# A change to a kernel

A Trainium2 kernel in raw Bass. Each change is traced through the code before it is run; then its result is given, and at the end why.

## The kernel

This version passes the check below. Parts that the changes do not touch are left out, as marked.

~~~python
from contextlib import ExitStack
import numpy as np
import concourse.bass as bass
from concourse import mybir
F32 = mybir.dt.float32
F16 = mybir.dt.float16
BF16 = mybir.dt.bfloat16
ALU = mybir.AluOpType
ACT = mybir.ActivationFunctionType
AX_X = mybir.AxisListType.X
P = 128
BATCH, SEQ, DM = 2, 1024, 256
TOK = BATCH * SEQ
KT = DM // P
HQK, RATIO, HD = 16, 2, 128
HV = HQK * RATIO
CH = 128
NCH = SEQ // CH
UNITS = NCH * RATIO
GU = 8
NG = UNITS // GU
HALVES = HQK * BATCH
TAPS = 4
EPS_LN, EPS_RMS = 1e-5, 1e-6
C_T, C_X = 64.0, 4096.0
BS = 16
NB_ = P // BS
SIZES = [16, 32, 64]
LV = len(SIZES)
NX = 2 * LV
NLO = 4 * (LV - 1)
NT_EV = NLO + 2
SOLVE = 18
NE, FE, FS = 8, 176, 352
PARTS = 3
FALL = NE * FE + FS
FT = -(-FALL // P)
BLK = 512
NBLK = TOK // BLK
TILES = ["k", "q", "v0", "v1"]
TILE_COL = {"q": 0, "k": 1, "v0": 2, "v1": 3}
ORDER = {
    "pe":
        "Ba.0 P.k Bb.0 P.q Bc.0 Ba.1 R.0 R.1 Bb.1 Z.0 Bc.1 P.v0 Ba.2 S.q K.0 K.1 Bb.2 Z.1 Bc.2 KK.0 Ba.3 KK.1 KK.2 "
        "Bb.3 KK.3 Bc.3 P.v1 Ba.4 V.0 V.1 Bb.4 V.2 Bc.4 Z.2 V.3 Ba.5 O.0 Bb.5 Z.3 Bc.5 O.1 Ba.6 Bb.6 X.1.0 Bc.6 "
        "X.1.1 Ba.7 M.1.0 Y.0.1 Bb.7 X.2.0 M.1.1 Bc.7 Y.0.0 X.2.1 M.2.0 O.2 O.3 X.3.0 M.2.1 Y.1.1 X.3.1 M.3.0 Y.1.0 "
        "M.3.1",
    "act":
        "gates Ba.0 P.k Bb.0 P.q conv.k Bc.0 Ba.1 R.0 R.1 Bb.1 Z.0 conv.q decay P.v0 Ba.2 K.0 K.1 Bb.2 conv.v0 Bc.1 "
        "Z.1 Ba.3 KK.0 Bb.3 KK.1 Bc.2 P.v1 KK.2 Bc.3 conv.v1 Ba.4 V.0 V.1 Bb.4 V.2 Z.2 D V.3 Ba.5 Bc.4 Bb.5 KK.3 "
        "O.0 Bc.5 Ba.6 Bb.6 X.1.0 O.1 Bc.6 Z.3 Ba.7 X.1.1 M.1.0 Bb.7 X.2.0 M.1.1 Bc.7 M.2.0 X.2.1 O.2 O.3 X.3.0 "
        "M.2.1 X.3.1 M.3.0 M.3.1",
    "dve":
        "Ba.0 decay conv.k Bc.0 Ba.1 conv.q Be.0 Bc.1 norm_k Ba.2 conv.v0 cols Bc.2 KK.0 Ba.3 KK.1 S.q KK.2 KK.3 "
        "Be.1 Be.2 Bc.3 conv.v1 Ba.4 D Bc.4 Ba.5 Be.3 Be.4 Bc.5 Ba.6 X.1.0 Bc.6 Ba.7 X.1.1 Be.5 M.1.0 X.2.0 Be.6 "
        "Bc.7 M.1.1 Y.0.0 Y.0.1 Be.7 X.2.1 M.2.0 X.3.0 M.2.1 Y.1.1 X.3.1 Y.1.0",
    "pool":
        "Bc.0 norm_k decay Bc.1 KK.0 Bc.2 zero.0 I.0 cols KK.1 KK.2 Bc.3 zero.1 Bc.4 I.1 KK.3 X.1.0 Bc.5 Bc.6 X.1.1 "
        "X.2.0 Bc.7 X.2.1 X.3.0 X.3.1",
}
def half_order(engine):
    return [tuple(int(part) if part.isdigit() else part for part in word.split(".")) for word in ORDER[engine].split()]
STAGE_B = {"Ba", "Bb", "Bc", "Be", "Z", "O", "Y"}
def bank_fills(step):
    return {"P": [(*step, 0), (*step, 1)], "R": [step], "V": [step], "KK": [step], "K": [step],
            "Z": [step], "O": [step], "Y": [step]}.get(step[0], [])
class Half:
    def __init__(self, r, b, a=True, bb=True):
        self.r, self.b, self.a, self.bb = r, b, a, bb
        self.pa, self.pb = (b + 1) % 2, b % 2
        self.later = b >= 0
        fills = [f for s in self.steps("pe") for f in bank_fills(s)]
        self.fill = {f: i for i, f in enumerate(fills)}
        self.per_bank = sum(len(bank_fills(s)) for s in half_order("pe")) // 2
        self.bank_base = sum(len(bank_fills(s)) for s in half_order("pe") if s[0] not in STAGE_B) // 2
    def steps(self, engine):
        return [s for s in half_order(engine) if (self.bb if s[0] in STAGE_B else self.a)]
    def A(self, per, k):
        return self.r * (2 * per) + ((self.b + 1) * per + k)
    def B(self, per, k):
        return self.r * (2 * per) + (self.b * per + k)
    def before(self):
        return self.r * 2 + (self.b + 1)
    def loads_a(self, per):
        return self.r * per + ((self.b + 1) // 2 + 1) * per
    def loads_b(self, per):
        return self.r * per + (self.b // 2 + 1) * per
    def bank(self, fill):
        return self.fill[fill] % 2
    def latest(self, fills, own=None):
        every = [*fills, own] if own else fills
        return [f for f in fills
                if not any(self.fill[f] < self.fill[g] and self.bank(f) == self.bank(g) for g in every)]
    def nth(self, fill):
        i = self.fill[fill] // 2 + 1
        if not self.later:
            return i
        return self.r * (2 * self.per_bank) + (self.bank_base + self.b * self.per_bank + i)
def blocks(t, s, g, part, odd):
    cols = t[:, part, g * GU:(g + 1) * GU, :]
    return cols.rearrange("p u (q two e) -> p u q two e", two=2, e=s)[:, :, :, odd, :]
def build(nc, d_x, d_wqkv, d_wz, d_wo, d_conv, d_wba, d_dt, d_alog, d_norm, d_c, d_wmod,
          d_gate, d_wg, d_wu, d_wd, d_cst, d_lmask, d_ipat, d_expert, d_lower, out):
    rows_dram = nc.dram_tensor("gate_rows", (HALVES, UNITS * CH), F32).ap()
    cols_dram = nc.dram_tensor("gate_columns", (HALVES, P, 2, UNITS), F32).ap()
    n_dram = nc.dram_tensor("n_rows", (UNITS, P + 1, P), F32).ap()
    t_dram = nc.dram_tensor("block_inverses", (2, 2, UNITS, NB_, BS, BS), F16).ap()
    with ExitStack() as keep:
        def sb(name, shape, dt=F32, ctx=keep):
            return ctx.enter_context(nc.sbuf_tensor(name, shape, dt))
        def sem(name):
            return keep.enter_context(nc.semaphore(name))
# ... lines 113 to 117 left out
        def layernorm_sems(tag):
            return {k: sem(f"{tag}_{k}") for k in
                    ("mean", "xc", "sq", "var", "ve", "sd", "newton", "diag", "wide", "xn", "h")}
# ... lines 121 to 137 left out
        def ln_act(act, s, xc, xc_sq, small):
            for n in range(NBLK):
                act.wait_ge(s["xc"], n + 1)
                nc.scalar.activation(xc_sq[:, :, n * BLK:(n + 1) * BLK], xc[:, :, n * BLK:(n + 1) * BLK],
                                     ACT.Square).then_inc(s["sq"], 1)
            act.wait_ge(s["ve"], 1)
            nc.scalar.activation(small[:, 1], small[:, 0], ACT.Sqrt).then_inc(s["sd"], 1)
        def ln_dve(dve, s, src, xc, diag, small, ps_mean, ps_var, shift, scale):
            for n in range(NBLK):
                dve.wait_ge(s["mean"], n + 1)
                nc.vector.tensor_tensor(xc[:, :, n * BLK:(n + 1) * BLK], src[:, :, n * BLK:(n + 1) * BLK],
                                        ps_mean[:, n, :].unsqueeze(1).to_broadcast([P, KT, BLK]),
                                        ALU.subtract).then_inc(s["xc"], 1)
            ve, sd = small[:, 0], small[:, 1]
            dve.wait_ge(s["var"], 1)
# ... lines 153 to 164 left out
            for t in range(TOK // P):
                ins = nc.vector.tensor_scalar(diag[:, t * P:(t + 1) * P], ident, small[:, 1, t:t + 1], None, ALU.mult)
                if t % (BLK // P) == BLK // P - 1:
                    ins.then_inc(s["diag"], 1)
            for n in range(NBLK):
                dve.wait_ge(s["wide"], n + 1)
# ... lines 171 to 200 left out
        with ExitStack() as c1:
# ... lines 202 to 213 left out
            NT = TOK // P
# ... lines 215 to 226 left out
            psA = c1.enter_context(nc.psum_tensor("psA1", [P, 4, BLK], F32))
            psB = c1.enter_context(nc.psum_tensor("psB1", [P, 4, BLK], F32))
# ... lines 229 to 275 left out
            def _(act):
                act.wait_ge(s_loadc, 32)
                nc.scalar.activation(scT[:], cT[:], ACT.Silu).then_inc(s_silu, 1)
                ln_act(act, s_ln, xc, xsq, small)
                act.wait_ge(s_load, 64)
                nc.scalar.activation(eA[:], alog[:], ACT.Exp).then_inc(s_eA, 1)
                act.wait_ge(s_chain, 3)
                nc.scalar.activation(uu[:], ab[:], ACT.Exp, scale=-1.0).then_inc(s_u, 1)
                for b in range(BATCH):
                    ps = psA[:, b, :].rearrange("p (c y k h) -> p c y k h", c=NCH, y=2, h=RATIO)
                    nc.scalar.activation(pack_v[:, b, 1], ps[:, :, 0], ACT.Sigmoid).then_inc(s_beta, 1)
            @block.gpsimd
            def _(pool):
                nc.gpsimd.memset(neghalf[:], -0.5).then_inc(s_half, 1)
                nc.gpsimd.memset(accT[:], 0.0).then_inc(s_half, 1)
            @block.vector
            def _(dve):
                dve.wait_ge(s_mod, 1)
                steps = [0]
                def link(ins):
                    steps[0] += 1
                    ins.then_inc(s_link, 1)
                    dve.wait_ge(s_link, steps[0])
                link(nc.vector.tensor_copy(mod[:].rearrange("p m k b -> p (m k b)"), psB[:, 0, 0:6 * KT * BATCH]))
                for m in (1, 4):
                    link(nc.vector.tensor_scalar(mod[:, m], mod[:, m], 1.0, None, ALU.add))
                for i, m in enumerate((2, 5)):
                    link(nc.vector.tensor_scalar(gneg[:, 0], mod[:, m], -1.0, None, ALU.mult))
                    link(nc.vector.tensor_tensor(gneg[:, 1], mod[:, m], gneg[:, 0], ALU.max))
                    link(nc.vector.tensor_scalar(gneg[:, 0], mod[:, m], 0.0, 2.0, ALU.is_ge, ALU.mult))
                    link(nc.vector.tensor_scalar(gneg[:, 0], gneg[:, 0], -1.0, None, ALU.add))
                    link(nc.vector.scalar_tensor_tensor(mod[:, m], gneg[:, 1], 0.25, gneg[:, 0], ALU.max, ALU.mult))
# ... lines 308 to 312 left out
                count = [0]
                def step(ins):
                    count[0] += 1
                    ins.then_inc(s_chain, 1)
                    dve.wait_ge(s_chain, count[0])
                a_ps = psA[:, 0:2, :].rearrange("p b (c y h) -> p (b c) y h", c=NCH, y=2)[:, :, 1, :]
# ... lines 319 to 343 left out
                    nc.vector.tensor_copy(rows[:, q, :], psA[:, q, 0:P]).then_inc(s_rowsv, 1)
        s_init = sem("constants_set")
        s_mask = sem("masks_loaded")
        s_alone = sem("waits_alone")
        half_done = {e: sem(f"half_done_{e}") for e in ("pe", "act", "dve", "pool")}
        ld_w = [sem(f"weights_loaded{i}") for i in range(2)]
        ld_zo = [sem(f"zo_loaded{i}") for i in range(2)]
        ld_gb = sem("rows_loaded")
        full = [sem(f"bank{i}_full") for i in range(2)]
        free = [sem(f"bank{i}_free") for i in range(2)]
        s_conv = sem("conv_steps")
        s_silu2 = sem("silu_done")
        s_sqr = sem("squares_ready")
        s_col = sem("col_steps")
        s_colp = sem("col_pool_steps")
        s_exp = sem("exp_done")
        s_diff = sem("diff_ready")
        s_dec = sem("decay_ready")
        s_slc = sem("slc_ready")
        s_kn = sem("norm_k_steps")
        s_kp = sem("norm_k_root")
        s_nh = sem("n_high")
        s_nl = sem("n_low")
        s_xi = sem("xf_identity")
        s_xh = sem("xi_high")
        s_xl = sem("xi_low")
        s_tlo = sem("t_low")
        s_att = sem("att_ready")
        s_qsum = sem("q_sums")
        s_msq = sem("msq_ready")
        s_ttf = sem("tt_summed")
        s_nscaled = sem("n_scaled")
        s_nst = sem("n_stored")
        s_nblk = sem("blocks_gathered")
        s_solve = sem("block_solve_steps")
        s_wh = sem("block_inverse_split")
        s_wt = sem("block_inverse_transposed")
# ... lines 381 to 400 left out
        with ExitStack() as c2:
            def sb2(name, shape, dt=F32):
                return sb(name, shape, dt, ctx=c2)
            qk = [sb2(f"qk{i}", [P, 2, SEQ]) for i in range(2)]
            ktok = [sb2(f"ktok{i}", [P, NCH, HD]) for i in range(2)]
            vs = [sb2(f"vs{i}", [P, NCH, RATIO, HD]) for i in range(2)]
            TT = [sb2(f"TT{i}", [P, UNITS, P]) for i in range(2)]
            att = [sb2(f"att{i}", [P, UNITS, P]) for i in range(2)]
            Tw = sb2("Tw", [P, UNITS, P])
            T16 = Tw[:].bitcast(F16).rearrange("p u i -> p (u i)").rearrange("p (z u i) -> p z u i", z=2, i=P)
            N16 = sb2("N16", [P, 2, UNITS, P], F16)
            XI = [sb2(f"XI{i}", [P, 2, GU, P], F16) for i in range(LV)]
            gb = sb2("gb", [P, UNITS, P])
            raw = [sb2(f"raw{i}", [P, TAPS - 1 + SEQ]) for i in range(2)]
            vT = sb2("vT", [P, RATIO, SEQ])
            TT16 = vT[:].bitcast(F16).rearrange("p r (u i) -> p r u i", i=P)
            XF = [raw[g][:, 4:4 + GU * 64].rearrange("p (u i) -> p u i", u=GU) for g in range(NG)]
            sqr = [N16[:, g].bitcast(F32).rearrange("p u i -> p (u i)") for g in range(2)]
            NB = sb2("NB", [P, BS * BS])
            W = sb2("W", [P, BS * BS])
            PR = sb2("PR", [P, 512])
            XR = sb2("XR", [P, 64])
            WH = sb2("WH", [P, 2, 2, BS, BS], F16)
            def square(t, offset, *dims):
                return bass.AP(t[:].tensor, t[:].offset + offset, [t[:].ap[0], *[list(d) for d in dims]])
            zs = [sb2(f"zs{i}", [P, 2, RATIO * HD]) for i in range(2)]
            onT = sb2("onT", [P, RATIO, BLK])
            wq = [sb2(f"wq{i}", [P, KT, 4 * HD]) for i in range(2)]
            wz = [sb2(f"wz{i}", [P, KT, RATIO * HD]) for i in range(2)]
            wo = [sb2(f"wo{i}", [P, RATIO, DM]) for i in range(2)]
            cw = [sb2(f"cw{i}", [P, 4, TAPS]) for i in range(2)]
            col = [sb2(f"col{i}", [P, 2, UNITS]) for i in range(2)]
            lmask = sb2("lmask", [P, LV, 64], mybir.dt.uint8)
            ones = sb2("ones", [P, 1])
            ipat = sb2("ipat", [P, LV, 64], F16)
            expo = sb2("expo", [P, NCH])
            msq = sb2("msq", [P, NCH])
            pw = sb2("pw", [P, NCH])
            ssk = sb2("ssk", [P, NCH])
            rk = sb2("rk", [P, NCH])
            nsc = sb2("nsc", [P, UNITS])
            sc = [sb2(f"sc{i}", [P, UNITS]) for i in range(2)]
            slc = [sb2(f"slc{i}", [P, UNITS]) for i in range(2)]
            eg = [sb2(f"eg{i}", [P, UNITS]) for i in range(2)]
            neg = [sb2(f"neg{i}", [P, UNITS]) for i in range(2)]
            egl = [sb2(f"egl{i}", [P, UNITS]) for i in range(2)]
            rq = [sb2(f"rq{i}", [P, NCH]) for i in range(2)]
            rq2 = [sb2(f"rq2{i}", [P, NCH]) for i in range(2)]
            S = sb2("S", [P, RATIO * HD])
            R = sb2("R", [P, RATIO * HD])
# ... lines 451 to 457 left out
            def ps2(name):
                return c2.enter_context(nc.psum_tensor(name, [P, BLK], F32))
# ... lines 460 to 463 left out
            def run_halves(eng, name, step, first=None):
                def one(h):
                    for s in h.steps(name):
                        step(h, s)
                    eng.drain().then_inc(half_done[name], 1)
                one(Half(0, -1, bb=False))
                with eng.Fori(0, HALVES // 2 - 1) as r:
                    one(Half(r, 0))
                    one(Half(r, 1))
                one(Half(HALVES // 2 - 1, 0))
                one(Half(HALVES // 2 - 1, 1, a=False))
            def constants(eng):
                eng.wait_ge(s_init, 7 + 2 * LV)
            def waited_alone(eng):
                eng.sem_inc(s_alone, 1)
            @block.sync
            def _(sp):
# ... lines 481 to 484 left out
                def blocks_step(h):
                    for i in range(4):
                        sp.wait_ge(s_nscaled, h.A(4, i + 1))
                        sp.dma_start(n_dram[4 * i:4 * i + 4, 0:P, :].rearrange("u j i -> j u i"),
                                     gb[:, 4 * i:4 * i + 4, :]).then_inc(s_nst, 16)
                    sp.wait_ge(s_nst, h.A(64, 64))
                    sp.dma_start(NB[:].rearrange("p (k r) -> p k r", r=BS),
                                 bass.AP(n_dram.tensor, 0, [[BS * P + BS, UNITS * NB_], [P, BS], [1, BS]])
                                 ).then_inc(s_nblk, 16)
                    sp.wait_ge(s_wh, h.A(2, 2))
# ... lines 495 to 497 left out
                    for y_, (t, stored, landed) in enumerate(((T16, s_tst, s_t16), (TT16, s_ttst, s_tt16))):
                        sp.wait_ge(s_zero, h.A(2, y_ + 1))
                        waited_alone(sp)
                        sp.wait_ge(stored, h.A(16, 16))
                        for k in range(NB_):
# ... lines 503 to 505 left out
                for kh, b in ((0, 0), (0, 1)):
                    sp.dma_start(wq[b][:], d_wqkv[kh]).then_inc(ld_w[b], 16)
                    sp.dma_start(cw[b][:], d_conv[kh]).then_inc(ld_w[b], 16)
                    sp.dma_start(col[b][:], cols_dram[BATCH * kh + b]).then_inc(ld_w[b], 16)
                    if b == 0:
                        sp.dma_start(gb[:].rearrange("p u t -> p (u t)"),
# ... lines 512 to 544 left out
            def _(pe):
                mm = nc.tensor.matmul
                def fill(h, f):
                    i = h.bank(f)
                    if h.later or h.nth(f) > 1:
                        pe.wait_ge(free[i], h.nth(f) - 1)
                    return pp[i], full[i]
                def step(h, s):
# ... lines 553 to 623 left out
                    elif kind == "M":
# ... lines 625 to 629 left out
                        if x or h.later:
                            pe.wait_ge(s_tlo, h.A(NLO, min(2 * x, NLO)))
                            if x in (0, NX - 1):
                                pe.wait_ge(s_tev, h.A(NT_EV, 2 * x - (x == NX - 1)))
                        size = SIZES[l - 1]
                        xi = XI[l - 1]
                        def product(half, k, z, t):
                            for u in range(GU):
                                cols = slice(u * 64, (u + 1) * 64)
                                flags = dict(start=(k == 0 and u == 0), stop=(k == 2 and u == GU - 1))
                                if half == 0:
                                    last = mm(ta[:, cols], TT16[:, t, g * GU + u, :], blocks(xi, size, 0, z, 0)[:, u],
                                              **flags)
                                else:
                                    last = mm(tb[:, cols], xi[:, z, u, :], blocks(TT16, size, g, t, 1)[:, u], **flags)
                            return last
# ... lines 646 to 680 left out
                    elif kind == "Z":
                        ps, done = fill(h, s)
                        if s[1] == 0:
                            pe.wait_ge(ld_zo[b], h.loads_b(32))
# ... lines 685 to 690 left out
                    elif kind == "O":
                        ps, done = fill(h, s)
                        pe.wait_ge(s_on, h.B(8, 2 * s[1] + 2))
                        for r in range(RATIO):
# ... lines 695 to 698 left out
                    elif kind == "Y":
                        ps, done = fill(h, s)
                        for f in h.latest([("O", 2 * s[1]), ("O", 2 * s[1] + 1)], own=s):
                            pe.wait_ge(free[h.bank(f)], h.nth(f))
# ... lines 703 to 710 left out
            def _(act):
                def content(h, f):
                    act.wait_ge(full[h.bank(f)], h.nth(f))
                    return pp[h.bank(f)], free[h.bank(f)]
                def step(h, s):
                    kind, a, b = s[0], h.pa, h.pb
                    if kind == "P":
# ... lines 718 to 727 left out
                        for hf in range(2):
                            ps, done = content(h, (*s, hf))
                            at = TAPS - 1 + hf * BLK
                            nc.scalar.activation(raw[i % 2][:, at:at + BLK], ps[:], ACT.Copy).then_inc(done, 1)
                    elif kind == "conv":
                        i = TILES.index(s[1])
                        act.wait_ge(s_conv, h.A(16, 4 * i + 4))
                        t = {"k": qk[a][:, 1, :], "q": qk[a][:, 0, :], "v0": vT[:, 0, :], "v1": vT[:, 1, :]}[s[1]]
                        nc.scalar.activation(t, t, ACT.Silu).then_inc(s_silu2, 1)
                        if i == 1:
                            if h.later:
                                act.wait_ge(half_done["pe"], h.before())
                            act.wait_ge(s_silu2, h.A(4, 2))
                            nc.scalar.activation(sqr[1], t, ACT.Square).then_inc(s_sqr, 1)
                    elif kind == "gates":
                        act.wait_ge(ld_gb, h.A(16, 16))
                        act.wait_ge(ld_w[a], h.loads_a(48))
                        if h.later:
                            act.wait_ge(half_done["dve"], h.before())
                        nc.scalar.activation(egl[a][:], gb[:, :, CH - 1], ACT.Exp).then_inc(s_exp, 1)
                        nc.scalar.activation(eg[a][:], col[a][:, 0, :], ACT.Exp).then_inc(s_exp, 1)
                    elif kind == "decay":
                        for g in range(NG):
                            act.wait_ge(s_diff, h.A(2, g + 1))
                            t = gb[:, g * GU:(g + 1) * GU, :]
                            nc.scalar.activation(t, t, ACT.Exp).then_inc(s_exp, 1)
                    elif kind == "R":
                        ps, done = content(h, s)
                        if h.later:
                            act.wait_ge(half_done["pe"], h.before())
                        nc.scalar.activation(ktok[a][:, 4 * s[1]:4 * s[1] + 4, :].rearrange("p c d -> p (c d)"),
                                             ps[:], ACT.Copy).then_inc(done, 1)
                        if s[1] == 1:
                            for f in h.latest([("R", 0), ("R", 1)]):
                                act.wait_ge(free[h.bank(f)], h.nth(f))
                            nc.scalar.activation(sqr[0], ktok[a][:].rearrange("p c d -> p (c d)"),
                                                 ACT.Square).then_inc(s_sqr, 1)
                    elif kind == "K":
                        ps, done = content(h, s)
                        nc.scalar.activation(qk[a][:, 1, s[1] * BLK:(s[1] + 1) * BLK], ps[:],
                                             ACT.Copy).then_inc(done, 1)
                    elif kind == "V":
                        ps, done = content(h, s)
                        if h.later:
                            act.wait_ge(half_done["dve"], h.before())
                        nc.scalar.activation(vs[a][:, 2 * s[1]:2 * s[1] + 2].rearrange("p c r d -> p (c r d)"), ps[:],
                                             ACT.Copy).then_inc(done, 1)
                    elif kind == "KK":
                        act.wait_ge(free[h.bank(s)], h.nth(s))
                        if h.later:
# ... lines 778 to 780 left out
                        us = slice(4 * s[1], 4 * s[1] + 4)
                        nc.scalar.activation(N16[:, 0, us, :], gb[:, us, :], ACT.Copy).then_inc(s_nh, 1)
                    elif kind == "D":
                        act.wait_ge(s_wh, h.A(2, 2))
                        nc.scalar.activation(WH[:, 1], WH[:, 0].rearrange("p z r c -> p z c r"),
                                             ACT.Copy).then_inc(s_wt, 1)
                    elif kind == "X":
                        _, l, g = s
                        x = (l - 1) * NG + g
                        size = SIZES[l - 1]
                        act.wait_ge(s_xcp, h.A(NX, x + 1))
                        if g == 1:
                            act.wait_ge(s_tfull, h.A(NT_EV, min(2 * x, NT_EV - 1)))
                        nc.scalar.activation(blocks(XI[l - 1], size, 0, 0, 0),
                                             XF[g].rearrange("p u (q e) -> p u q e", e=size),
                                             ACT.Copy).then_inc(s_xh, 1)
                    elif kind == "M":
                        _, l, g = s
                        x = (l - 1) * NG + g
                        size = SIZES[l - 1]
                        split = lambda t: t[:].rearrange("p (u q e) -> p u q e", u=GU, e=size)
                        if l < LV:
                            for i, (ps, t) in enumerate(((ta, T16), (tb, TT16))):
                                act.wait_ge(s_tfull, h.A(NT_EV, 2 * x + i + 1))
                                nc.scalar.activation(blocks(t, size, g, 0, i), split(ps), ACT.Copy,
                                                     scale=1.0 / C_X).then_inc(s_tev, 1)
                        else:
                            act.wait_ge(s_tfull, h.A(NT_EV, 2 * x + 1 - g))
                            if h.later:
                                act.wait_ge(half_done["pe"], h.before())
                            nc.scalar.activation(TT[a][:, g * GU:(g + 1) * GU, 64:],
                                                 tb[:].rearrange("p (u e) -> p u e", u=GU), ACT.Copy,
                                                 scale=1.0 / C_X).then_inc(s_tev, 1)
                    elif kind == "Ba":
                        c = s[1]
                        if c == 0:
# ... lines 817 to 820 left out
                        for r in range(RATIO):
                            last = nc.scalar.activation(t1[c % 2][:, r * HD:(r + 1) * HD],
                                                        bk[:, 256 + r * HD:256 + (r + 1) * HD], ACT.Copy,
                                                        scale=eg[b][:, 2 * c + r:2 * c + r + 1])
                        last.then_inc(s_bkfree, 1)
                    elif kind == "Bb":
# ... lines 827 to 832 left out
                        last.then_inc(s_y, 1)
                    elif kind == "Bc":
                        c = s[1]
                        act.wait_ge(s_o, h.B(8, c + 1))
# ... lines 837 to 846 left out
                    elif kind == "O":
# ... lines 848 to 852 left out
                        nc.scalar.activation(onT[:, :, (i % 2) * 256:(i % 2) * 256 + 256],
                                             ps[:].rearrange("p (r n) -> p r n", r=RATIO), ACT.Copy,
                                             scale=normw[:, 0:1]).then_inc(done, 1)
                run_halves(act, "act", step)
            @block.vector
            def _(dve):
                v = nc.vector
                def content(h, f):
                    dve.wait_ge(full[h.bank(f)], h.nth(f))
                    return pp[h.bank(f)], free[h.bank(f)]
                def written(h, f):
                    dve.wait_ge(free[h.bank(f)], h.nth(f))
                def step(h, s):
                    kind, a, b = s[0], h.pa, h.pb
                    if kind == "conv":
                        i = TILES.index(s[1])
                        for hf in range(2):
                            written(h, ("P", s[1], hf))
                        t = {"k": qk[a][:, 1, :], "q": qk[a][:, 0, :], "v0": vT[:, 0, :], "v1": vT[:, 1, :]}[s[1]]
                        w = cw[a][:, TILE_COL[s[1]], :]
                        if i == 0:
# ... lines 874 to 885 left out
                    elif kind == "S":
                        dve.wait_ge(s_qsum, h.A(1, 1))
                        v.tensor_scalar(msq[:], tx[0][:, 0:NCH], 1.0 / HD, EPS_RMS, ALU.mult,
                                        ALU.add).then_inc(s_msq, 1)
                    elif kind == "norm_k":
                        dve.wait_ge(s_sqr, h.A(2, 2))
                        v.tensor_reduce(ssk[:], sqr[0].rearrange("p (c d) -> p c d", d=HD), AX_X,
                                        ALU.add).then_inc(s_kn, 1)
                        dve.wait_ge(s_kn, h.A(3, 1))
                        v.tensor_scalar(ssk[:], ssk[:], HD * EPS_RMS, None, ALU.add).then_inc(s_kn, 1)
                        dve.wait_ge(s_kp, h.A(1, 1))
                        v.tensor_tensor(ktok[a][:], ktok[a][:], rk[:].unsqueeze(2).to_broadcast([P, NCH, HD]),
                                        ALU.mult).then_inc(s_kn, 1)
                    elif kind == "cols":
                        if h.later:
                            dve.wait_ge(half_done["act"], h.before())
                        dve.wait_ge(s_dec, h.A(2, 2))
                        v.tensor_scalar(sc[a][:], col[a][:, 1, :], 1.0 / C_T, None, ALU.mult).then_inc(s_col, 1)
                        v.tensor_scalar(nsc[:], col[a][:, 1, :], -C_T, None, ALU.mult).then_inc(s_col, 1)
                        v.scalar_tensor_tensor(slc[a][:], col[a][:, 1, :], 1.0 / C_T, gb[:, :, CH - 1], ALU.mult,
                                               ALU.mult).then_inc(s_col, 1)
                        v.tensor_scalar(neg[a][:], eg[a][:], -1.0, None, ALU.mult).then_inc(s_col, 1)
                    elif kind == "decay":
                        dve.wait_ge(s_exp, h.A(4, 1))
                        for u in range(UNITS):
                            ins = v.tensor_scalar(gb[:, u, :], gb[:, u, :], col[a][:, 0, u:u + 1], 0.0, ALU.subtract,
                                                  ALU.min)
                            if u % GU == GU - 1:
                                ins.then_inc(s_diff, 1)
                    elif kind == "KK":
                        ps, done = content(h, s)
                        i = s[1]
                        dve.wait_ge(s_dec, h.A(2, i // 2 + 1))
                        if i == 0:
                            dve.wait_ge(s_col, h.A(4, 4))
                        pv = ps[:].rearrange("p (j m i) -> p j m i", j=2, m=2)
                        grp = lambda t: t[:, 4 * i:4 * i + 4, :].rearrange("p (j r) i -> p j r i", r=RATIO)
                        v.tensor_tensor(grp(att[a]), pv[:, :, 0, :].unsqueeze(2).to_broadcast([P, 2, RATIO, P]),
                                        grp(gb), ALU.mult).then_inc(s_att, 1)
                        dve.wait_ge(s_att, h.A(4, i + 1))
                        for u in range(4 * i, 4 * i + 4):
                            last = v.scalar_tensor_tensor(gb[:, u, :], pv[:, (u - 4 * i) // 2, 1, :], nsc[:, u:u + 1],
                                                          gb[:, u, :], ALU.mult, ALU.mult)
                        last.then_inc(done, 1)
                        written(h, s)
                        dve.sem_inc(s_nscaled, 1)
                    elif kind == "D":
# ... lines 933 to 986 left out
                        v.scalar_tensor_tensor(WH[:, 0, 1], w3, C_T, WH[:, 0, 0], ALU.mult,
                                               ALU.subtract).then_inc(s_wh, 1)
                    elif kind == "X":
                        _, l, g = s
# ... lines 991 to 993 left out
                        dve.wait_ge(s_xfull, h.A(NX, x + 1))
                        waited_alone(dve)
                        v.copy_predicated(
                            XF[g], lmask[:, l - 1, :].unsqueeze(1).to_broadcast([P, GU, 64]),
                            tx[g][:].rearrange("p (u e) -> p u e", u=GU)).then_inc(s_xcp, 1)
                    elif kind == "M" and s[1] < LV:
                        _, l, g = s
                        x = (l - 1) * NG + g
                        size = SIZES[l - 1]
                        split = lambda t: t[:].rearrange("p (u q e) -> p u q e", u=GU, e=size)
                        for ps, t, odd in ((ta, T16, 0), (tb, TT16, 1)):
                            dve.wait_ge(s_tev, h.A(NT_EV, 2 * x + odd + 1))
                            v.scalar_tensor_tensor(blocks(t, size, g, 1, odd), split(ps), 1.0 / C_X,
                                                   blocks(t, size, g, 0, odd), ALU.mult,
                                                   ALU.subtract).then_inc(s_tlo, 1)
                    elif kind == "Ba":
                        c = s[1]
                        dve.wait_ge(s_afull, h.B(8, c + 1))
# ... lines 1012 to 1015 left out
                        last.then_inc(s_r, 1)
                    elif kind == "Bc":
                        c = s[1]
                        dve.wait_ge(s_cfull, h.B(8, c + 1))
# ... lines 1020 to 1033 left out
                        v.tensor_tensor(o[c % 2][:], t1[c % 2][:], bo[:, 0:256], ALU.add).then_inc(s_o, 1)
                    elif kind == "Be":
                        c = s[1]
                        written(h, ("Z", c // 2))
# ... lines 1038 to 1054 left out
                for i in range(2):
                    v.memset(raw[i][:, 0:TAPS - 1], 0.0).then_inc(s_init, 1)
                v.memset(ones[:], 1.0).then_inc(s_init, 1)
                v.memset(expo[:], -0.5).then_inc(s_init, 1)
                v.memset(msq[:], 0.0).then_inc(s_bkfree, 1)
                dve.wait_ge(s_mask, 32)
                v.memset(W[:], 0.0).then_inc(s_solve, 1)
                dve.wait_ge(s_solve, 1)
                v.memset(square(W, 0, (BS + 1, BS)), 1.0).then_inc(s_init, 1)
                v.tensor_copy(lmask[:].rearrange("p l c -> p (l c)"),
                              Tw[:].bitcast(mybir.dt.uint32).rearrange("p u i -> p (u i)")[:, 0:LV * 64]
                              ).then_inc(s_init, 1)
                v.tensor_copy(ipat[:].rearrange("p l c -> p (l c)"),
                              Tw[:].rearrange("p u i -> p (u i)")[:, 512:512 + LV * 64]).then_inc(s_init, 1)
                for i in range(LV):
                    v.tensor_scalar(XI[i][:, 0], ident.unsqueeze(1).to_broadcast([P, GU, P]), C_X, None,
                                    ALU.mult).then_inc(s_init, 1)
                    v.memset(XI[i][:, 1], 0.0).then_inc(s_init, 1)
                constants(dve)
                run_halves(dve, "dve", step)
            @block.gpsimd
            def _(pool):
                g_ = nc.gpsimd
                def step(h, s):
                    kind, a, b = s[0], h.pa, h.pb
                    if kind == "norm_k":
                        pool.wait_ge(s_kn, h.A(3, 2))
                        g_.tensor_tensor(rk[:], ssk[:], expo[:], ALU.pow).then_inc(s_kp, 1)
                    elif kind == "decay":
                        for g in range(NG):
                            pool.wait_ge(s_exp, h.A(4, 3 + g))
                            t = gb[:, g * GU:(g + 1) * GU, :]
                            waited_alone(pool)
                            g_.affine_select(out=t, in_=t, compare_op=ALU.is_ge, fill=0.0, base=0,
                                             pattern=[[0, GU], [1, P]], channel_multiplier=-1).then_inc(s_dec, 1)
                    elif kind == "cols":
                        pool.wait_ge(s_msq, h.A(1, 1))
                        g_.tensor_tensor(pw[:], msq[:], expo[:], ALU.pow).then_inc(s_colp, 1)
                        pool.wait_ge(s_colp, h.A(3, 1))
                        waited_alone(pool)
                        g_.tensor_scalar(rq[a][:], pw[:], 1.0 / HD, None, ALU.mult).then_inc(s_colp, 1)
                        pool.wait_ge(s_colp, h.A(3, 2))
                        g_.tensor_tensor(rq2[a][:], rq[a][:], rq[a][:], ALU.mult).then_inc(s_colp, 1)
                    elif kind == "KK":
                        pool.wait_ge(s_nh, h.A(4, s[1] + 1))
                        us = slice(4 * s[1], 4 * s[1] + 4)
                        g_.tensor_tensor(N16[:, 1, us, :], gb[:, us, :], N16[:, 0, us, :],
                                         ALU.subtract).then_inc(s_nl, 1)
                    elif kind == "zero":
                        if s[1] == 0:
                            if h.later:
                                pool.wait_ge(half_done["pe"], h.before())
                                pool.wait_ge(half_done["dve"], h.before())
                            t = Tw[:].rearrange("p u i -> p (u i)")
                        else:
                            f = ("V", 3)
                            pool.wait_ge(full[h.bank(f)], h.nth(f))
                            t = vT[:].rearrange("p r n -> p (r n)")
                        waited_alone(pool)
                        g_.memset(t, 0.0).then_inc(s_zero, 1)
                    elif kind == "I":
                        g = s[1]
                        pool.wait_ge(s_conv, h.A(16, 16))
                        waited_alone(pool)
                        g_.tensor_copy(XF[g], ipat[:, 0, :].unsqueeze(1).to_broadcast([P, GU, 64])).then_inc(s_xi, 1)
                    elif kind == "X":
                        _, l, g = s
                        x = (l - 1) * NG + g
                        size = SIZES[l - 1]
                        pool.wait_ge(s_xh, h.A(NX, x + 1))
                        g_.tensor_tensor(blocks(XI[l - 1], size, 0, 1, 0),
                                         XF[g].rearrange("p u (q e) -> p u q e", e=size),
                                         blocks(XI[l - 1], size, 0, 0, 0), ALU.subtract).then_inc(s_xl, 1)
                        if l < LV:
                            pool.wait_ge(s_xl, h.A(NX, x + 1))
                            waited_alone(pool)
                            g_.tensor_copy(XF[g], ipat[:, l, :].unsqueeze(1).to_broadcast([P, GU, 64])
                                           ).then_inc(s_xi, 1)
                        if l == LV:
                            us = slice(g * GU, (g + 1) * GU)
                            pool.wait_ge(s_tlo, h.A(NLO, NLO - 2 + 2 * g))
                            if h.later:
                                pool.wait_ge(half_done["pe"], h.before())
                            g_.tensor_tensor(TT[a][:, us, 0:64], TT16[:, 0, us, 0:64], TT16[:, 1, us, 0:64],
                                             ALU.add).then_inc(s_ttf, 1)
                    elif kind == "Bc":
                        c = s[1]
                        pool.wait_ge(s_osq, h.B(8, c + 1))
                        if c >= 2:
                            pool.wait_ge(s_on, h.B(8, c - 1))
                        f = ff[c % 2]
                        waited_alone(pool)
                        g_.tensor_scalar(f[:, 0], oss[c % 2][:], rq2[b][:, c:c + 1], float(HD * EPS_RMS),
                                         ALU.mult, ALU.add).then_inc(s_f, 1)
                        pool.wait_ge(s_f, h.B(24, 3 * c + 1))
                        g_.tensor_tensor(f[:, 1], f[:, 0], neghalf[:, 0:RATIO], ALU.pow).then_inc(s_f, 1)
                        pool.wait_ge(s_f, h.B(24, 3 * c + 2))
                        waited_alone(pool)
                        g_.tensor_scalar(f[:, 2], f[:, 1], rq[b][:, c:c + 1], float(np.sqrt(HD)), ALU.mult,
                                         ALU.mult).then_inc(s_f, 1)
                constants(pool)
                run_halves(pool, "pool", step)
        mid.close()
        s_ld3 = sem("expert_loads")
        s_ldx3 = sem("x_reloaded")
        s_ln2 = layernorm_sems("ln2")
        s_x1 = sem("x1_ready")
        s_lg = sem("logits")
        s_rt = sem("router_steps")
        s_re = sem("router_exp")
        s_ct = sem("combine_transposed")
        s_ex = sem("experts_cast")
        s_cv = sem("combine_copied")
        s_gu = sem("hidden_products")
        s_sg = sem("silu_gate")
        s_g3 = sem("gated_steps")
        s_y3 = sem("block_products")
        s_out = sem("block_done")
        s_st = sem("stores")
        NT = TOK // P
        with ExitStack() as c3:
# ... lines 1176 to 1202 left out
            psA = c3.enter_context(nc.psum_tensor("psA3", [P, 4, BLK], F32))
            psB = c3.enter_context(nc.psum_tensor("psB3", [P, 4, BLK], F32))
# ... lines 1205 to 1207 left out
            PAIRS = SEQ // BLK
            @block.sync
            def _(sp):
                for dst, src in ((x3[:], d_x), (means[:], d_cst[:, 3])):
                    sp.dma_start(dst, src).then_inc(s_ldx3, 16)
                for dst, src in ((wgate[:], d_gate), (expert[:], d_expert), (lower[:], d_lower), (wg[:], d_wg),
                                 (wu[:], d_wu), (wd[:], d_wd)):
                    sp.dma_start(dst, src).then_inc(s_ld3, 16)
                for r in range(PAIRS):
                    for b in range(BATCH):
                        sp.wait_ge(s_out, KT * (r * BATCH + b + 2))
                        at = b * SEQ + r * BLK
                        sp.dma_start(out[:, :, at:at + BLK], xc[:, :, at:at + BLK]).then_inc(s_st, 16)
                sp.wait_ge(s_st, 16 * NBLK)
# ... lines 1222 to 1264 left out
            def _(act):
                ln_act(act, s_ln2, xc, xsq, small)
                act.wait_ge(s_ld3, 16 * 6)
                nc.scalar.activation(expert16[:], expert[:], ACT.Copy).then_inc(s_ex, 1)
                act.wait_ge(s_rt, 3)
                nc.scalar.activation(pr[:], lg[:], ACT.Exp).then_inc(s_re, 1)
                with act.Fori(0, PAIRS) as r:
                    for b in range(BATCH):
# ... lines 1273 to 1278 left out
            def _(dve):
# ... lines 1280 to 1290 left out
                count = [0]
                def step(ins):
                    count[0] += 1
                    ins.then_inc(s_rt, 1)
                    dve.wait_ge(s_rt, count[0])
                per_e = lambda t: t[:].unsqueeze(2).to_broadcast([P, NT, NE])
# ... lines 1297 to 1338 left out
def kernel(L0_attn_x, L0_attn_W_qkvz, L0_attn_W_ba, L0_attn_conv_w, L0_attn_dt_bias, L0_attn_A_log, L0_attn_norm_w,
# ... lines 1340 to 1344 left out
    def by_channel(w):
        return c(np.asarray(w).T.reshape(KT, P, -1).transpose(1, 0, 2))
# ... lines 1347 to 1349 left out
    conv = np.asarray(L0_attn_conv_w)
# ... lines 1351 to 1357 left out
    def features(routed, shared):
        return np.concatenate([routed.reshape(NE * FE, DM), shared, np.zeros((pad, DM), routed.dtype)])
# ... lines 1360 to 1362 left out
    cols = np.arange(64)
# ... lines 1364 to 1368 left out
    experts = (expert_of[None, :] == np.tile(np.arange(NE + 1), PARTS)[:, None]).astype(np.float32)
# ... lines 1370 to 1382 left out
    args = [nc.dram_tensor(f"in_{k}", a.shape, mybir.dt.from_np(a.dtype), kind="ExternalInput").ap()
            for k, a in arrays.items()]
    out = nc.dram_tensor("out_dram", (P, KT, TOK), F32, kind="ExternalOutput").ap()
# ... lines 1386 to 1390 left out
~~~

## The check

Each version is built for the chip and then run in the instruction-level simulator with its race detector on. The run must end, and the outputs must be finite and agree with the reference within bounds. A version can fail by a data race, a semaphore race, a deadlock, NaN or inf, wrong values, a read of memory that it has not written, or a refusal by the build. The simulator fills memory that was never written with NaN and refuses most reads of bytes that still belong to an earlier tile. The race detector takes semaphore waits and drains, with what follows from them, as order. Queue order serves between TensorE's matmuls and transposes, except in the row-tile case below; on another engine it does not order a compute instruction's write after an earlier compute instruction's read, whatever the distance. It also counts as data races, when nothing orders them, two engines on one PSUM bank and 32-partition quadrant, reads included; two matmuls from different row tiles of one tiling mode into one bank and quadrant; and two Pool instructions in which different Q7 cores both read or both write the same 16 partitions, the cores being counted from each operand's start partition. A wait on an engine's compute instruction covers its earlier compute instructions. Most reads of SBUF or PSUM bytes last written under another tensor's name are refused, padding included.

## Change 1, to the kernel above

~~~diff
--- before.py
+++ after.py
@@ -51,7 +51,7 @@
         "O.0 Bc.5 Ba.6 Bb.6 X.1.0 O.1 Bc.6 Z.3 Ba.7 X.1.1 M.1.0 Bb.7 X.2.0 M.1.1 Bc.7 M.2.0 X.2.1 O.2 O.3 X.3.0 "
         "M.2.1 X.3.1 M.3.0 M.3.1",
     "dve":
-        "Ba.0 decay conv.k Bc.0 Ba.1 conv.q Be.0 Bc.1 norm_k Ba.2 conv.v0 cols Bc.2 KK.0 Ba.3 KK.1 S.q KK.2 KK.3 "
+        "Ba.0 conv.k Bc.0 Ba.1 conv.q Be.0 Bc.1 norm_k Ba.2 conv.v0 cols Bc.2 KK.0 Ba.3 KK.1 S.q KK.2 KK.3 "
         "Be.1 Be.2 Bc.3 conv.v1 Ba.4 D Bc.4 Ba.5 Be.3 Be.4 Bc.5 Ba.6 X.1.0 Bc.6 Ba.7 X.1.1 Be.5 M.1.0 X.2.0 Be.6 "
         "Bc.7 M.1.1 Y.0.0 Y.0.1 Be.7 X.2.1 M.2.0 X.3.0 M.2.1 Y.1.1 X.3.1 Y.1.0",
     "pool":
@@ -417,6 +417,7 @@
             XF = [raw[g][:, 4:4 + GU * 64].rearrange("p (u i) -> p u i", u=GU) for g in range(NG)]
             sqr = [N16[:, g].bitcast(F32).rearrange("p u i -> p (u i)") for g in range(2)]
             NB = sb2("NB", [P, BS * BS])
+            gneg_col = sb2("gneg_col", [P, UNITS])
             W = sb2("W", [P, BS * BS])
             PR = sb2("PR", [P, 512])
             XR = sb2("XR", [P, 64])
@@ -746,11 +747,15 @@
                             act.wait_ge(half_done["dve"], h.before())
                         nc.scalar.activation(egl[a][:], gb[:, :, CH - 1], ACT.Exp).then_inc(s_exp, 1)
                         nc.scalar.activation(eg[a][:], col[a][:, 0, :], ACT.Exp).then_inc(s_exp, 1)
+                        nc.scalar.activation(gneg_col[:], col[a][:, 0, :], ACT.Copy, scale=-1.0).then_inc(s_diff, 1)
                     elif kind == "decay":
-                        for g in range(NG):
-                            act.wait_ge(s_diff, h.A(2, g + 1))
-                            t = gb[:, g * GU:(g + 1) * GU, :]
-                            nc.scalar.activation(t, t, ACT.Exp).then_inc(s_exp, 1)
+                        act.wait_ge(s_diff, h.A(1, 1))
+                        act.wait_ge(s_exp, h.A(4, 1))
+                        for u in range(UNITS):
+                            last = nc.scalar.activation(gb[:, u, :], gb[:, u, :], ACT.Exp,
+                                                        bias=gneg_col[:, u:u + 1])
+                            if u % GU == GU - 1:
+                                last.then_inc(s_exp, 1)
                     elif kind == "R":
                         ps, done = content(h, s)
                         if h.later:
@@ -905,13 +910,6 @@
                         v.scalar_tensor_tensor(slc[a][:], col[a][:, 1, :], 1.0 / C_T, gb[:, :, CH - 1], ALU.mult,
                                                ALU.mult).then_inc(s_col, 1)
                         v.tensor_scalar(neg[a][:], eg[a][:], -1.0, None, ALU.mult).then_inc(s_col, 1)
-                    elif kind == "decay":
-                        dve.wait_ge(s_exp, h.A(4, 1))
-                        for u in range(UNITS):
-                            ins = v.tensor_scalar(gb[:, u, :], gb[:, u, :], col[a][:, 0, u:u + 1], 0.0, ALU.subtract,
-                                                  ALU.min)
-                            if u % GU == GU - 1:
-                                ins.then_inc(s_diff, 1)
                     elif kind == "KK":
                         ps, done = content(h, s)
                         i = s[1]
~~~

### Trace

**1. Hunks.**
- `ORDER["dve"]`: the word `decay` leaves the list, so DVE goes from `Ba.0` to `conv.k`.
- New SBUF tensor `gneg_col`, [128, 16] fp32, 64 bytes per partition, a single copy.
- ACT `gates`: a third activation reads `col[a][:, 0, :]`, writes `gneg_col` and increments `s_diff`.
- ACT `decay`: waits `s_diff` at `h.A(1, 1)` and `s_exp` at `h.A(4, 1)`, then runs sixteen Exp activations in place on `gb[:, u, :]` with a pointer bias. It increments `s_exp` at u = 7 and u = 15.
- DVE `decay` is removed: the wait `s_exp >= h.A(4, 1)`, the subtraction, the `ALU.min` with 0.0, and two increments of `s_diff`.

**2. Do the semaphore counts still agree?** `A(per, k)` is `r*2*per + (b+1)*per + k`. The prologue Half(0, -1) gives `s_diff` target 1. Half(0, 0) gives 2, Half(0, 1) gives 3, Half(3, 0) gives 3*2+1+1 = 8, and the final half has `a=False`. Eight A halves each increment once, so 1 to 8 match. `s_exp` per half is egl, eg, u = 7 and u = 15, which is four as before. Pool's targets 3 and 4 are the two decay groups, all from ACT in order. The printed lines show no other user of `s_diff`, and the counts close.

**3. Is `gneg_col` written before it is read, and is its rewrite ordered?** The bias read in `decay` follows `act.wait_ge(s_diff, h.A(1, 1))`, which covers the write under the same name. The next half rewrites the one buffer while the previous half's Exp instructions have read it. ACT queue order is no order for a write after a read here.

The chain is: the Exp at u = 15 increments `s_exp`, Pool waits for it in `decay`, and its select increments `s_dec`. DVE `cols` waits `s_dec` at `h.A(2, 2)`, and DVE drains into `half_done["dve"]`. ACT `gates` waits `half_done["dve"]` at `h.before()` before all three activations when `h.later`. The rewrite is ordered.

**4. Is the in-place Exp on `gb` ordered?** `gates` waits `ld_gb` first, which covers the load. The egl activation reads column 127 of every unit. Its read must finish before `decay` overwrites it, and `act.wait_ge(s_exp, h.A(4, 1))` covers it. The Exp instructions touch sixteen disjoint [128, 128] slices. Pool group 0 waits for the increment at u = 7, and a wait on one ACT instruction covers its earlier ones. Group 1 waits for u = 15. No other engine touches `gb` between the load and the select in the printed lines.

**5. Which order goes with DVE's removed wait?** That wait told DVE that ACT had passed `gates`, hence that the weights and `col` were loaded. The next DVE word, `conv.k`, starts with `written(h, ("P", s[1], hf))`, a wait on `free` raised by ACT's `P.k` copies. ACT's order is `gates Ba.0 P.k`, so those waits cover `gates` and what ACT had waited for. They come before `conv.k` touches any operand. `Ba.0` stood before the old decay and is not altered.

DVE `cols` later reads `col[a]`, `eg[a]` and `gb`. It waits `s_dec` at 2, which implies the `s_exp` increments and with them eg and egl. No printed dependency is lost.

**6. Can the later load into `col[a]` overtake the new read?** The wait of the refill lies in left-out lines of the sync block. The last printed reader of `col[a]` is still DVE `cols`, after `s_dec`, hence after the new ACT activation. A refill safe for `cols` is ordered after the new read as well.

**7. Can the new order deadlock?** ACT `decay` now depends only on ACT's own `gates`, not on DVE. Pool depends on ACT, and DVE on Pool at `cols`. One edge back from DVE to ACT has gone and none was added, so no new cycle exists.

**8. Are the operands legal and is there space?** The Trainium skill's ScalarE page gives `func(scale * in + bias)` with immediate or [128, 1] pointer operands. `gneg_col[:, u:u + 1]` is such a bias in SBUF, fp32, with all 128 partitions. Copy with a constant scale is already used in `M`. Growth is 64 bytes. The full SBUF total cannot be formed from the printed allocations.

**9. Is the arithmetic still the same?** Before, the argument was `min(gb - col, 0)`, then Exp. Now it is `gb - col`, then Exp, with no clamp. `affine_select` keeps elements where `t - p >= 0` and fills the rest with 0. In the kept triangle a cumulative negative log gate at a later t is no greater than at p, so the clamp was idle there, rounding aside. In the other triangle, t < p, the difference is positive. The old code turned it into exp(0) = 1; the new code leaves exp of a positive sum.

How large does it get? At p = 127, t = 0 it is the sum of about 127 per-token decays. fp32 Exp overflows above about 88.7, so a mean per-token decay near 0.70 is enough. The gates come from `eA = exp(alog)` and an exp-based chain whose closing lines are left out, as is the drawing of `alog` and `dt`. With a rate of 1 and a softplus around zero, 0.69 per token gives about 88. Any head with a larger rate passes the limit. The skill's ScalarE page, too, names overflow far positive for exp.

**10. Does the select hide such an inf?** The fill replaces the element, so `att` and the scaled `gb` would see 0 and the output could remain finite. But `gb` itself would hold inf between ACT's write and Pool's select, and Pool's `in_=t` reads it. The check names finite outputs, and a simulator that tests instruction results or operands for finiteness would stop there. Nothing printed bounds the difference below 88, and the removed `ALU.min` was the only bound.

**11. Weighing.** The semaphores, buffer reuse and order of the new ACT path close on printed lines: `half_done["dve"]` for `gneg_col`, `s_exp` for `gb`, and `written` for `conv.k`. The only open fault is the dropped clamp, which depends on the size of the drawn gates and would be met at the first ACT `decay`. The forecast is inf in `gb` on the way. A pass remains possible if the gates are small or if only the final outputs are judged, since the select overwrites that triangle.

Verdict before the run: it produces NaN or inf (chance of passing: 45 in 100).

### Result

The version produced NaN or inf.

~~~text
NonfiniteError: dt.float32@gb_set:[[2048, 128], [1, 128]]_acted has 7616 nonfinite elements, 46.484375%
~~~

## Trying a fix

Steps 9 and 10 found this fault. The message's 7616 nonfinite elements, 46.484375% of 128 by 128 in `gb`, fit the strict t < p triangle of 8128. The repair bounds the argument at 0 before Exp, on ACT; the select comes too late.

~~~diff
--- before.py
+++ after.py
@@ -418,5 +418,4 @@
             sqr = [N16[:, g].bitcast(F32).rearrange("p u i -> p (u i)") for g in range(2)]
             NB = sb2("NB", [P, BS * BS])
-            gneg_col = sb2("gneg_col", [P, UNITS])
             W = sb2("W", [P, BS * BS])
             PR = sb2("PR", [P, 512])
@@ -748,13 +747,14 @@
                         nc.scalar.activation(egl[a][:], gb[:, :, CH - 1], ACT.Exp).then_inc(s_exp, 1)
                         nc.scalar.activation(eg[a][:], col[a][:, 0, :], ACT.Exp).then_inc(s_exp, 1)
-                        nc.scalar.activation(gneg_col[:], col[a][:, 0, :], ACT.Copy, scale=-1.0).then_inc(s_diff, 1)
                     elif kind == "decay":
-                        act.wait_ge(s_diff, h.A(1, 1))
                         act.wait_ge(s_exp, h.A(4, 1))
-                        for u in range(UNITS):
-                            last = nc.scalar.activation(gb[:, u, :], gb[:, u, :], ACT.Exp,
-                                                        bias=gneg_col[:, u:u + 1])
-                            if u % GU == GU - 1:
-                                last.then_inc(s_exp, 1)
+                        for g in range(NG):
+                            for u in range(g * GU, (g + 1) * GU):
+                                last = nc.scalar.activation(gb[:, u, :], gb[:, u, :], ACT.Relu, scale=-1.0,
+                                                            bias=col[a][:, 0, u:u + 1])
+                            last.then_inc(s_diff, 1)
+                            act.wait_ge(s_diff, h.A(2, g + 1))
+                            t = gb[:, g * GU:(g + 1) * GU, :]
+                            nc.scalar.activation(t, t, ACT.Exp, scale=-1.0).then_inc(s_exp, 1)
                     elif kind == "R":
                         ps, done = content(h, s)
~~~

Relu of `col - gb`, negated by the Exp's scale, is exactly `min(gb - col, 0)`, so every exponential is at most 1. DVE stays free of decay, and the negated column is no longer needed. `s_diff` gets two increments per half and is waited on before each in-place Exp; `s_exp` keeps four. The `s_exp` wait still protects the egl read. Remaining risks are a left-out reader of `s_diff`, a left-out order that leaned on DVE's old decay wait, or a fault hidden so far. Chance of passing: 85 in 100.

The patched version passed the check.

The pass confirms that bounding the argument before Exp, on ACT alone, cures the fault, and that nothing relied on DVE's `decay` in this run; the version was not run on a chip. It gives up `gneg_col` and the single activation per unit: in each of the two groups eight Relu now precede one Exp, with a wait between them. Masking the triangle with a large negative value before Exp is another place to mend. The `s_exp` wait was not tested alone.

## Why change 1 failed

The deciding rule is the message's: a nonfinite result of an ACT activation is refused at that activation, although Pool's `fill=0.0` would replace it later. Before the change, `ALU.min` with 0.0 in DVE's `decay` kept every argument of ACT's Exp on `gb` at or below 0.

On a chip likely only the checker objects: the printed readers of the masked triangle wait on `s_dec`, after the select's fill. This is not run.

The trace in hindsight. Steps 9 and 10 decided it. Step 2 stops its count too early: "Half(3, 0) gives 3*2+1+1 = 8" is right as a sum, but that is not the last A half, and "Eight A halves" is false. `HALVES` is 16 * 2 = 32, so the last A half is Half(15, 0), with target 15*2+1+1 = 32, and there are 32 A halves; the counts still match. Step 9's gate sizes were a guess, since the input lines are left out; the result settles that they are large enough. It also settles step 10's doubt whether an intermediate inf stops the run. Step 6 leaned on the left-out refill wait; the patched version reads `col[a]` in the Relu instead, still before `cols`, and passed.

To carry over. When a clamp before Exp is removed because a later select discards the affected triangle, check the size of the discarded arguments: this check refuses the inf at the Exp itself, so where those arguments can overflow it, a clamp or a mask must come before the Exp.
